# A change to a kernel

A Trainium2 kernel in raw Bass. Each change is traced through the code before it is run; then its result is given, and at the end why.

## The inputs

From the reference program:

~~~python
kernel_name = 'mk_gnn_ffn_d2_gnn_r8_1ed52c'
~~~

The reference program's inputs, by name, type and shape:

~~~text
x: float32 [6250, 256]
src: int32 [106250]
dst: int32 [106250]
edge_weight: float32 [106250]
L0_gnn_W6: float32 [256, 256]
L0_gnn_b6: float32 [256]
L0_gnn_W7: float32 [256, 256]
L0_gnn_b7: float32 [256]
L0_gnn_Wp: float32 [256, 256]
L0_gnn_bp: float32 [256]
L0_ffn_Wr: float32 [256, 8]
L0_ffn_br: float32 [8]
L0_ffn_W1: float32 [8, 256, 512]
L0_ffn_b1: float32 [8, 512]
L0_ffn_W2: float32 [8, 512, 256]
L0_ffn_b2: float32 [8, 256]
L0_ffn_gamma: float32 [256]
L0_ffn_beta: float32 [256]
L1_gnn_W1: float32 [256, 256]
L1_gnn_b1: float32 [256]
L1_gnn_W2: float32 [256, 256]
L1_gnn_b2: float32 [256]
L1_ffn_gate_w: float32 [256, 8]
L1_ffn_gate_b: float32 [8]
L1_ffn_w1: float32 [8, 256, 1024]
L1_ffn_b1: float32 [8, 1024]
L1_ffn_w2: float32 [8, 1024, 256]
L1_ffn_b2: float32 [8, 256]
~~~

## The kernel

This version passes the check below. Parts that the changes do not touch are left out, as marked.

~~~python
import concourse.bass as bass
from concourse import mybir
from contextlib import ExitStack
N = 6250
D = 256
NE = 106250
P = 128
NT = -(-N // P)
NP = NT * P
LAST = N - (NT - 1) * P
U = 7
VR = 4
RL = 4 * U
GROUPS = ((0, 2), (2, 4), (4, 5), (5, 6), (6, 7))
NI = NT // U
KC = D // P
# ... lines 17 to 24 left out
NGR = NC // Q
AHEAD = 4
# ... lines 27 to 34 left out
FIRST, LAP = 6, 12
assert FIRST + LAP * NI + 4 + U <= NBT
NG = -(-NE // (P * P)) * P // Q
BK = 4
# ... lines 39 to 48 left out
GT = U * P
EM = E1 + 1
DG = D + EM
DONE = [max(0, ((g - 7) * 242) >> 10) for g in range(NGR)]
READY = [min([g for g in range(NGR) if DONE[g] > t], default=NGR) for t in range(NT)]
TAIL = min(t for t in range(NT) if READY[t] + AHEAD >= NGR)
EARLY = {READY[t] + AHEAD: t for t in range(TAIL)}
# ... lines 56 to 58 left out
class Count:
# ... lines 60 to 65 left out
    def now(self, back=0):
        v = self.base + self.k - back
        return v if self.i is None else v + self.per * self.i
# ... lines 69 to 76 left out
def gnn_ffn(nc, x, src, dst, edge_weight, W6, b6, W7, b7, Wp, bp, Wr, br, W1a, b1a, W2a, b2a, gamma, beta,
            G1, g1, G2, g2, gate_w, gate_b, w1, b1, w2, b2, out):
    f32, i32, u32, i16, bf16 = (mybir.dt.float32, mybir.dt.int32, mybir.dt.uint32, mybir.dt.int16, mybir.dt.bfloat16)
    ALU, ACT, AX, ENG = mybir.AluOpType, mybir.ActivationFunctionType, mybir.AxisListType, mybir.EngineType
    def ts(t, w):
        return bass.ds(t * w, w)
# ... lines 83 to 94 left out
    with ctx:
# ... lines 96 to 99 left out
        X = sb("X", [P, NT * D])
        ACC = sb("ACC", [P, (NT + 1) * D])
        WORK = sb("WORK", [P, 14912])
# ... lines 103 to 106 left out
        XIN = sb("XIN", [P, U * D])
        XT = sb("XT", [P, U * D])
        WA = sb("WA", [P, KC * D])
        WBC = sb("WBC", [P, 2 * KC * D])
        BA = sb("BA", [P, D])
        BB = sb("BB", [P, D])
        BC = sb("BC", [P, D])
        GAM = sb("GAM", [P, D])
        BET = sb("BET", [P, D])
        IDN = sb("IDN", [P, P])
# ... lines 117 to 124 left out
        VALID = sb("VALID", [P, NT])
        MV = sb("MV", [P, NT * 2])
        RS = sb("RS", [P, NT])
        SD = sb("SD", [P, NT])
        DINV = sb("DINV", [P, NT])
        ST7 = sb("ST7", [P, U * 6])
        MV7 = sb("MV7", [P, U * 2])
# ... lines 132 to 138 left out
        DIX = sb("DIX", [P, Q])
# ... lines 140 to 143 left out
        B7C = sb("B7C", [P, KC])
# ... lines 145 to 147 left out
        EPSL = sb("EPSL", [P, 1])
# ... lines 149 to 163 left out
        PS = [PSA[:, b * 512:(b + 1) * 512] for b in range(8)]
# ... lines 165 to 189 left out
        WB, WC = WBC[:, 0:KC * D], WBC[:, KC * D:2 * KC * D]
# ... lines 191 to 199 left out
        META = WORK[:, 3 * U * D:3 * U * D + 2 * EC]
        EWO = XT
        GMIN, GMAX = XIN[:, 0:NG], XIN[:, NG:2 * NG]
        EXF = XIN[0:1, 2 * NG:3 * NG + 1]
        SPT = XIN[0:1, 2 * EC - NG:2 * EC].bitcast(i32)
# ... lines 205 to 215 stand in the diff
        REDO, REDO_T, REDO_Y = FT0[0], FT0[1], STAGED[0]
        SCALED = [WORK[:, 9984 + k * D:9984 + (k + 1) * D] for k in range(3)]
        HIDDEN = [WORK[:, 10752 + k * D:10752 + (k + 1) * D] for k in range(3)]
        SQUARES = WORK[:, 11520:11520 + D]
        BOUND = WORK[0:1, RS_ * Q * ROW1 + NPW:RS_ * Q * ROW1 + NPW + NGR]
        LATE = WORK[0:1, RS_ * Q * ROW1 + NPW + NGR:RS_ * Q * ROW1 + NPW + NGR + 2]
# ... lines 222 to 248 left out
        LG, SQD = WORK[:, GZ:GZ + NT * EM], [WORK[:, GZ + NT * EM + k * D:GZ + NT * EM + (k + 1) * D] for k in range(2)]
# ... lines 250 to 254 left out
        s_x, s_e, s_w, s_par = sem("x_loaded"), sem("edges_loaded"), sem("weights_loaded"), sem("parameters_loaded")
# ... lines 256 to 268 left out
        s_vb, s_sb = sem("variances_of_batch"), sem("deviations_of_batch")
# ... lines 270 to 274 left out
        s_free, s_tick = sem("groups_summed"), sem("ticks")
        s_row = [sem(f"rows_gathered_{q}") for q in range(RS_)]
        s_rx = [sem(f"first_rows_gathered_{q}") for q in range(PX)]
        s_sel, s_mx = sem("selection_ready"), sem("selection_more")
        s_p, s_pe = sem("sums_ready"), sem("sums_more")
        s_vx, s_sums = sem("further_window_steps"), sem("layer_summed")
        s_ri, s_rr = sem("wide_group_indices"), sem("wide_group_rows")
        s_rp, s_rs = sem("wide_group_products"), sem("wide_group_roots")
# ... lines 283 to 285 left out
        s_u2, s_rd = sem("second_product"), sem("rows_redone")
        s_u3, s_h7, s_d3, s_a3 = sem("third_up"), sem("third_hidden"), sem("third_product"), sem("third_added")
        s_xn, s_xb = sem("node_sums_begun"), sem("node_sums_biased")
        s_u5, s_a5, s_u6, s_a6 = sem("fifth_product"), sem("fifth_taken"), sem("sixth_product"), sem("sixth_added")
        s_nrv, s_own = sem("length_scales_ready"), sem("own_rows_loaded")
        s_tt, s_ft = sem("sums_transposed"), sem("transposed_sums_copied")
# ... lines 292 to 311 left out
        s_dv = sem("vector_steps")
# ... lines 313 to 338 left out
        def by_block(v):
            return v.rearrange("p (c n) -> p c n", c=KC)
        def window_count(engine, g):
            return nc.values_load_multi_w_load_instructions(
                EXTRA[0:1, bass.ds(g, 1)], engines=(engine,), min_val=0, max_val=NP // W,
                skip_runtime_bounds_check_because="a count of windows of nodes")[1][0]
        def stage(t):
            s = t % (2 * U)
# ... lines 347 to 354 stand in the diff
            return PS[5 if t <= TAIL else t - TAIL + 1][:, 0:D]
# ... lines 356 to 368 stand in the diff
            return PS[4 + n % 2][:, 0:D]
        def slot_g(n):
            return PS[6][:, n * EM:(n + 1) * EM]
        def gate_of(j):
# ... lines 373 to 377 left out
            return counts_of(v, j).rearrange("p (e s) -> p s e", e=E1)
        def chosen_of(v, j):
            return slots_of(v, j)[:, 1:U * (GROUPS[j][1] - GROUPS[j][0]) + 1, :]
        def ends_of(v, j, s):
# ... lines 382 to 389 stand in the diff
            engine.dma_start(into[:, 0:nb * P].rearrange("p (k j) -> p k j", j=P),
                             edges[0:nb * blk].rearrange("(k p j) -> p k j", p=P, j=P)).then_inc(s_e, 16)
            engine.dma_start(into[0:rr, nb * P:nb * P + P],
                             edges[nb * blk:nb * blk + rr * P].rearrange("(p j) -> p j", j=P)).then_inc(s_e, 16)
            engine.dma_start(into[rr:rr + 1, nb * P:nb * P + tail],
                             edges[nb * blk + rr * P:NE].rearrange("(p j) -> p j", p=1)).then_inc(s_e, 16)
        @block.sync
        def _(sp):
            full = NT - 1
# ... lines 399 to 406 left out
            def store_table(k, tab):
                for i in range(NI):
                    b = i % 2
                    for u in range(U):
                        t = U * i + u
                        sp.wait_ge(s_put, NT * k + t + 1)
                        sp.dma_start(tab[t * P:(t + 1) * P, 0:D], sums(t) if k >= TAB3 else stage(t)).then_inc(s_st[b], 16)
                    if i:
                        sp.wait_ge(s_st[1 - b], stores_before(k, 1 - b) + 16 * U * ((i - 1) // 2 + 1))
                        sp.sem_inc(s_stg, U)
                sp.wait_ge(s_st[0], stores_before(k, 0) + 16 * U * 4)
                sp.sem_inc(s_stg, U)
            def tile_landed(k, t):
                sp.wait_ge(s_st[t % 2], stores_before(k, t % 2) + 16 * (t // 2 + 1))
                sp.sem_inc(s_stg, 1)
            def store_tiles(k, tab):
# ... lines 423 to 433 left out
                sp.sem_inc(s_stg, NT - TAIL)
            redone = sp.alloc_register("redone_rows")
            sp.reg_mov(redone, 1)
            def store_redone(tab):
                with sp.If(window_count(ENG.SP, NG + 1) > 0):
                    with sp.Fori(0, NT) as t:
                        sp.wait_ge(s_rd, sp.snap(redone))
                        sp.sem_inc(s_tick, 1)
                        sp.dma_start(tab[ts(t, P), 0:D], REDO_Y).then_inc(s_rs, 16)
# ... lines 443 to 447 left out
            sp.dma_start(WA[:, :].rearrange("p (k d) -> p k d", k=KC),
                         W6.rearrange("(k p) d -> p k d", p=P)).then_inc(s_w, 16)
# ... lines 450 to 457 left out
            with nc.allow_non_contiguous_dma(reason="256 elements, once"):
                sp.dma_start(B7C[:, :], b7.rearrange("(c p) -> p c", p=P)).then_inc(s_par, 16)
# ... lines 460 to 476 left out
            def load_rows_again():
                sp.wait_ge(s_free, 4 + 2 * ROUND)
                sp.dma_start(X[:, 0:PXT * D].rearrange("p (t d) -> p t d", d=D),
                             x[0:PXT * P, :].rearrange("(t p) d -> p t d", p=P)).then_inc(s_x, 16)
            store_tiles(TAB2, tab2)
            store_redone(tab2)
            sp.wait_ge(s_sums, 1)
# ... lines 484 to 489 stand in the diff
                skip_runtime_bounds_check_because="an argmax over the experts")
            for k, e in enumerate(chosen):
                sp.dma_start(W1S[:, k * KC * F0:(k + 1) * KC * F0].rearrange("p (k f) -> p k f", k=KC),
                             W1a[bass.ds(e, 1), :, :].rearrange("e (k p) f -> p (e k) f", p=P)).then_inc(s_fw, 16)
                with nc.allow_non_contiguous_dma(reason="512 elements, once"):
                    sp.dma_start(B1S[:, k * FC0:(k + 1) * FC0],
                                 b1a[bass.ds(e, 1), :].rearrange("e (f p) -> p (e f)", p=P)).then_inc(s_fw, 16)
            for k, e in enumerate(chosen):
                sp.dma_start(W2S[:, k * FC0 * D:(k + 1) * FC0 * D].rearrange("p (k f) -> p k f", k=FC0),
                             W2a[bass.ds(e, 1), :, :].rearrange("e (k p) f -> p (e k) f", p=P)).then_inc(s_fl, 16)
                sp.dma_start(B2P[:, k * D:(k + 1) * D], b2a[bass.ds(e, 1), :].to_broadcast([P, D])).then_inc(s_fl, 16)
            for sb_t, dr in ((WA[:, :], G1), (WG, G2)):
                sp.dma_start(sb_t.rearrange("p (k d) -> p k d", k=KC)[:, :, 0:D],
                             dr.rearrange("(k p) d -> p k d", p=P)).then_inc(s_w, 16)
            for sb_t, dr in ((BA, g1), (BB, g2)):
                sp.dma_start(sb_t[:, :], dr.rearrange("(a d) -> a d", a=1).to_broadcast([P, D])).then_inc(s_w, 16)
# ... lines 506 to 509 left out
            for t in range(NT):
                if t:
                    sp.wait_ge(s_own, 16 * t)
                if t >= BK:
                    sp.wait_ge(s_free, 4 + 3 * NGR + t - BK + RS_ + 2)
                sp.dma_start(FT[t % BK], tab4[t * P:(t + 1) * P, :]).then_inc(s_own, 16)
# ... lines 516 to 529 left out
            sp.dma_start(out[full * P:N, :], X[0:LAST, full * D:NT * D]).then_inc(s_out, 16)
            sp.wait_ge(s_tt, 4 * NT)
            load_expert(0)
            for k in range(RL // U):
                sp.wait_ge(s_sct[k], 16 * U * len(range(k, NI, RL // U)))
# ... lines 535 to 546 left out
        def _(po):
# ... lines 548 to 582 left out
            def hold(semaphore, value):
                po.wait_ge(semaphore, value)
                po.sem_inc(s_tick, 1)
            turn = po.alloc_register("wide_turn")
# ... lines 587 to 665 left out
        def _(pe):
# ... lines 667 to 715 left out
            pe.wait_ge(s_w, 16)
            more, turn = pe.alloc_register("more_windows"), pe.alloc_register("wide_rows")
# ... lines 718 to 741 left out
            def gate_step(g):
                n, turn = divmod(g, 3)
# ... lines 744 to 747 left out
            def early_turn(layer, t):
                pe.wait_ge(s_free, 4 + NGR * layer + READY[t])
                if 0 < t <= TAIL:
                    pe.wait_ge(s_ft, NT * layer + t)
                for c in range(KC):
                    last = pe.transpose(early_f(t)[:, c * P:(c + 1) * P], sums(t)[:, c * P:(c + 1) * P], IDN[:, :])
                last.then_inc(s_tt, 1)
# ... lines 755 to 761 left out
            def early_product(layer, t):
                pe.wait_ge(s_ft, NT * layer + t + 1)
                if 0 < t <= TAIL:
                    if layer:
                        pe.wait_ge(s_a5, t)
# ... lines 767 to 772 stand in the diff
                    for c in range(KC):
                        last = pe.transpose(PS[0][:, c * P:(c + 1) * P], REDO[:, c * P:(c + 1) * P], IDN[:, :])
                    last.then_inc(s_pe, 1)
                    pe.reg_add(more, more, 1)
                    pe.wait_ge(s_mx, pe.snap(more))
                    tile_product(layer, PS[1][:, 0:D], REDO_T).then_inc(s_pe, 1)
                    pe.reg_add(more, more, 1)
            def sum_edges(layer):
                for g in range(NGR):
                    wait_rows(pe, layer, g)
                    if layer == 0:
                        pe.wait_ge(s_scl, g + 1)
                    else:
                        pe.wait_ge(s_sel, NGR * (layer - 1) + g + 1)
# ... lines 787 to 802 stand in the diff
                            pe.wait_ge(s_rr, pe.snap(turn))
                            pe.nop()
                            pe.reg_add(turn, turn, 16 * Q)
                            with pe.Fori(0, extra):
                                pe.wait_ge(s_mx, pe.snap(more))
# ... lines 808 to 860 stand in the diff
                    pe.matmul(PS[5][:, c:c + 1], RUN[k][:, c * P:(c + 1) * P], ONE[:, 0:1], start=(k == 0), stop=False)
                last = pe.matmul(PS[5][:, c:c + 1], ONE[:, :], NEG, start=False, stop=True)
            last.then_inc(s_tot, 1)
            pe.wait_ge(s_par, 144)
# ... lines 865 to 869 left out
            def turn_row(t):
                i, u = divmod(t, U)
                pe.wait_ge(s_xin, t + 1)
                if t >= BK:
                    pe.wait_ge(s_xt, t - BK + 1)
# ... lines 875 to 878 left out
            def up_products(i):
                pe.wait_ge(s_xt, U * (i + 1))
                for q in range(NU):
                    fe, hf = q // 2, q % 2
# ... lines 883 to 890 left out
            def down_products(i):
                pe.wait_ge(s_hid, NU * (i + 1) - 2)
                for u in range(U):
# ... lines 894 to 896 left out
                    if t >= BK:
                        pe.wait_ge(s_od, t - BK + 1)
# ... lines 899 to 918 left out
            pe.wait_ge(s_w, 112)
# ... lines 920 to 922 left out
            def positions(j):
                a, b = 0, E1 * (U * (GROUPS[j][1] - GROUPS[j][0]) + 1)
                if j:
                    pe.wait_ge(s_pos, j)
                pe.wait_ge(s_oh, j + 1)
# ... lines 928 to 939 stand in the diff
                for c in range(KC):
                    last = pe.matmul(slot_6(t), FT[t % BK][:, c * P:(c + 1) * P], WG[:, c * DG:(c + 1) * DG],
                                     start=(c == 0), stop=(c == KC - 1))
                last.then_inc(s_u6, 1)
# ... lines 944 to 948 left out
            def turn_block(e, r):
                k, rows = e % 2, min(P, CAP - r * P)
                if r >= BK:
                    pe.wait_ge(s_1x, RB * e + r - BK + 1)
# ... lines 953 to 960 left out
            for e in range(E1):
# ... lines 962 to 974 left out
                for r in range(RB):
# ... lines 976 to 978 left out
                    if e or r >= BK:
                        pe.wait_ge(s_1y, RB * e + r - BK + 1)
# ... lines 981 to 994 left out
        def _(ac):
            full = NT - 1
# ... lines 997 to 999 left out
            ac.dma_start(X[:, 0:full * D].rearrange("p (t d) -> p t d", d=D),
                         x[0:full * P, :].rearrange("(t p) d -> p t d", p=P)).then_inc(s_x, 16)
            ac.dma_start(X[0:LAST, full * D:NT * D], x[full * P:N, :]).then_inc(s_x, 16)
            ac.wait_ge(s_const, 14)
            def deviation_of_batch(i, n):
                ac.wait_ge(s_vb, NI * n + i + 1)
                ac.activation(SD[:, U * i:U * (i + 1)].rearrange("p (t a) -> p t a", a=1),
                              MV[:, 2 * U * i:2 * U * (i + 1)].rearrange("p (t c) -> p t c", c=2)[:, :, 1:2],
                              ACT.Sqrt, bias=EPSL[:, :]).then_inc(s_sb, 1)
            def normalise_first(t):
                if t >= 2 * U and t % U == 0:
                    ac.wait_ge(s_stg, t - U)
                ac.activation(stage(t), X[:, t * D:(t + 1) * D], ACT.Identity, bias=NMR[:, t:t + 1],
                              scale=RS[:, t:t + 1]).then_inc(s_put, 1)
# ... lines 1014 to 1035 left out
            def roots(g):
                h = slice(Q * (g % 4), Q * (g % 4 + 1))
                ac.wait_ge(s_prd, g + 1)
                ac.activation(DRT[:, h], PRD[:, h], ACT.Sqrt, bias=EPSD[:, :]).then_inc(s_dr, 1)
            def scale_selection(g):
                ac.wait_ge(s_nm, g + 1)
                for j in range(Q):
# ... lines 1043 to 1055 stand in the diff
                if 2 <= t < TAIL + 2:
                    ac.wait_ge(s_stg, NT * TAB2 + t - 1)
                ac.activation(staged(TAB2, t), early_p(t), ACT.Relu).then_inc(s_put, 1)
            for g in range(3):
# ... lines 1060 to 1076 left out
            turn = ac.alloc_register("wide_turn")
            ac.reg_mov(turn, 1)
            with ac.If(window_count(ENG.Activation, NG) > 0):
                with ac.Fori(0, NGR) as g:
                    with ac.If(window_count(ENG.Activation, g) > 0):
                        ac.wait_ge(s_rp, ac.snap(turn))
                        ac.activation(DRT[:, 0:Q], PRD[:, 0:Q], ACT.Sqrt, bias=EPSD[:, :]).then_inc(s_rs, 1)
# ... lines 1084 to 1086 left out
            def clear_sums():
                for first, end in ((0, U), (U, NT + 1)):
                    ac.activation(ACC[:, first * D:end * D], ZERO[:, :].to_broadcast([P, (end - first) * D]), ACT.Copy)\
                        .then_inc(s_accz, 1)
            ac.wait_ge(s_sums, 1)
            clear_sums()
# ... lines 1093 to 1118 stand in the diff
            ac.activation(SM[0:1, 48:56], SM[0:1, 40:48], ACT.Exp, bias=SM[0:1, 3:4]).then_inc(s_x1, 1)
            ac.wait_ge(s_e1, 3)
            ac.activation(SM[0:1, 113:114], SM[0:1, 112:113], ACT.Exp).then_inc(s_x1, 1)
            def copy_rows(i):
# ... lines 1123 to 1127 left out
            def gelus(i):
                for q in range(NU):
                    fe, hf = q // 2, q % 2
                    ac.wait_ge(s_up, NU * i + q + 1)
                    ac.activation(H0[:, fe * GT + hf * (GT // 2):fe * GT + (hf + 1) * (GT // 2)],
                                  PS[q % 4][:, 0:GT // 2], ACT.Gelu, bias=B1S[:, fe:fe + 1]).then_inc(s_hid, 1)
            def deviation_of_tiles(n, u0, u1):
                ac.wait_ge(s_v7, n)
                ac.activation(NR7[:, u0:u1].rearrange("p (u a) -> p u a", a=1),
                              MV7[:, 2 * u0:2 * u1].rearrange("p (u c) -> p u c", c=2)[:, :, 1:2],
                              ACT.Sqrt, bias=EPSL[:, :]).then_inc(s_d7, 1)
# ... lines 1139 to 1149 left out
            def shift_node(t):
                ac.wait_ge(s_xn, t + 1)
                x_t = X[:, t * D:(t + 1) * D]
                ac.activation(x_t, x_t, ACT.Identity, bias=NMR[:, t:t + 1]).then_inc(s_xb, 1)
            def length(t):
# ... lines 1155 to 1157 left out
                ac.activation(NRV[:, t:t + 1], SSQ[:, t:t + 1], ACT.Sqrt).then_inc(s_nr, 1)
            def stage_scaled(t):
# ... lines 1160 to 1162 left out
                ac.activation(staged(TAB4, t), HIDDEN[t % 3], ACT.Copy, scale=NRV[:, t:t + 1]).then_inc(s_put, 1)
# ... lines 1164 to 1182 left out
            with ac.If(window_count(ENG.Activation, NG + 1) > 0):
                with ac.Fori(0, NT):
                    ac.wait_ge(s_rp, ac.snap(turn))
                    ac.activation(DRT[:, 0:1], PRD[:, 0:1], ACT.Sqrt).then_inc(s_rs, 1)
                    ac.reg_add(turn, turn, 1)
                ac.nop()
            ac.wait_ge(s_sums, 3)
            clear_sums()
# ... lines 1191 to 1197 stand in the diff
                    ac.wait_ge(s_vb, NI * 3 + t - 1)
                ac.activation(SQD[t % 2], X[:, t * D:(t + 1) * D], ACT.Square, bias=LG[:, t * EM + E1:(t + 1) * EM],
                              accum_out=SSQ[:, t:t + 1]).then_inc(s_vb, 1)
                if t % U == U - 1:
                    i = t // U
                    ac.wait_ge(s_vb, NI * 3 + t + 1)
                    ac.activation(SD[:, U * i:U * (i + 1)], SSQ[:, U * i:U * (i + 1)], ACT.Sqrt, bias=EPSL[:, :],
                                  scale=1.0 / D).then_inc(s_sb, 1)
            def normalise(t):
# ... lines 1207 to 1211 left out
                ac.activation(RING[t % RL][:, 0:D], X[:, t * D:(t + 1) * D], ACT.Identity, bias=NMR[:, t:t + 1],
                              scale=RS[:, t:t + 1]).then_inc(s_nrm, 1)
# ... lines 1214 to 1217 left out
            for n in range(NT + KC):
# ... lines 1219 to 1221 left out
                ac.activation(XG[n % 2], slot_n(n), ACT.Copy).then_inc(s_lc, 1)
            ac.wait_ge(s_gate, NT + KC + 1)
            ac.activation(LG, PS[6][:, 0:NT * EM], ACT.Copy).then_inc(s_lc, 1)
            for c in range(KC):
                ac.activation(WG[:, c * DG + D:(c + 1) * DG], slot_g(NT + c), ACT.Copy).then_inc(s_lc, 1)
            ac.activation(GSUM[:, :], slot_g(NT + KC), ACT.Copy).then_inc(s_lc, 1)
# ... lines 1228 to 1264 left out
        def _(ve):
            def settle():
                ve.wait_ge(s_dv, dve.now())
            def hold(semaphore, value):
                ve.wait_ge(semaphore, value)
                ve.sem_inc(s_tick, 1)
# ... lines 1271 to 1339 left out
            for b in range(NBT):
# ... lines 1341 to 1356 left out
                i, turn = divmod(b - FIRST - LAP - 2, LAP)
# ... lines 1358 to 1383 left out
            z, zd, zx, zr, zw = (register(name, value) for name, value in (
# ... lines 1385 to 1445 left out
            def chained(ins):
                ins.then_inc(s_vx, 1)
                ve.reg_add(zx, zx, 1)
                hold(s_vx, ve.snap(zx))
            def window_of(g):
                return firsts[g // RS_][g % RS_]
            def redo_products(layer):
                with ve.Fori(0, NT) as t:
                    chained(ve.tensor_copy(REDO, ACC[:, ts(t, D)]))
                    ve.sem_inc(s_mx, 1)
# ... lines 1456 to 1458 left out
                    ve.sem_inc(s_mx, 1)
# ... lines 1460 to 1462 left out
                        redo_lengths(t)
                    else:
                        chained(ve.tensor_scalar(REDO_Y, PS[1][:, 0:D], 0.0, None, ALU.max))
                    ve.sem_inc(s_rd, 1)
# ... lines 1467 to 1472 stand in the diff
                chained(ve.tensor_tensor(REDO_T, REDO_Y, REDO_Y, ALU.mult))
                chained(ve.tensor_reduce(PRD[:, 0:1], REDO_T, AX.X, ALU.add))
                ve.sem_inc(s_rp, 1)
                hold(s_rs, ve.snap(zr))
                ve.reg_add(zr, zr, 1)
                chained(ve.tensor_scalar(DRI[:, 0:1], DRT[:, 0:1], 1e-12, None, ALU.max))
                chained(ve.reciprocal(DRI[:, 0:1], DRI[:, 0:1]))
# ... lines 1480 to 1486 stand in the diff
                    with ve.Fori(0, NGR) as g:
                        extra = window_count(ENG.DVE, g)
                        with ve.If(extra > 0):
                            base = a_node(first_node(g))
                            chained(ve.tensor_copy(IDX[:, :], edges(SRC, g)))
                            ve.sem_inc(s_ri, 1)
# ... lines 1493 to 1500 left out
                            with ve.Fori(0, extra) as e:
# ... lines 1502 to 1505 left out
                                ve.sem_inc(s_mx, 1)
                                hold(s_pe, ve.snap(z))
                                ve.reg_add(z, z, 1)
                                ve.reg_add(zu, zu, D)
                                chained(add_half(0, True, a_tile(ve.snap(zl))))
                                chained(add_half(0, False, a_tile(ve.snap(zu))))
                                ve.reg_mov(zx_next, zl)
# ... lines 1513 to 1518 stand in the diff
                ve.sem_inc(s_sums, 1)
            def wide_norms(g, base, extra):
                d = DIE[:, 0:Q]
                chained(select(SELD, edges(REL, g)))
                chained(degrees_of(DEGS, SELD, base))
# ... lines 1524 to 1534 left out
                ve.sem_inc(s_rp, 1)
# ... lines 1536 to 1615 left out
            def sum_edges(layer, between, tail=None):
                def choose(g):
                    if layer == 1:
                        for j in range(Q):
                            c = Q * g + j
                            last = ve.tensor_scalar(SEL[g % NS][:, j * P:(j + 1) * P], PLACES, DST[:, c:c + 1],
                                                    NRM[:, c:c + 1], ALU.is_equal, ALU.mult)
                        last.then_inc(s_sel, 1)
                    else:
                        place(SEL[g % NS], edges(DST, g)).then_inc(s_sel, 1)
                number_places()
                for g in range(AHEAD):
                    load_spots(g)
                    choose(g)
                for g in range(NGR):
                    spot = spots_of(g)
                    if layer != 2 and not g:
                        ve.wait_ge(s_accz, 3 if layer == 1 else 5)
                    ve.wait_ge(s_p, NGR * layer + g + 1)
                    add_sums(g % 4, spot).then_inc(s_free, 1)
                    if g + AHEAD < NGR:
                        load_spots(g + AHEAD)
                        choose(g + AHEAD)
                    between(g)
                    ve.wait_ge(s_free, 4 + NGR * layer + g + 1)
                if tail:
                    tail()
                wide_groups(layer)
# ... lines 1644 to 1651 left out
            def wide_degrees():
                with ve.If(window_count(ENG.DVE, NG) > 0):
                    with ve.Fori(0, NGR) as g:
                        extra = window_count(ENG.DVE, g)
                        with ve.If(extra > 0):
# ... lines 1657 to 1659 left out
                            with ve.Fori(0, extra) as e:
                                chained(ve.tensor_scalar(DRX[:, :], DRX[:, :], float(W), None, ALU.subtract))
                                chained(select(SDG[:, 0:Q * W], DRX[:, :]))
                                ve.sem_inc(s_dmx, 1)
# ... lines 1664 to 1683 left out
            ve.sem_inc(s_din, 1)
# ... lines 1685 to 1709 left out
            def add_bias(t):
                if t < NT:
                    x_t = X[:, t * D:(t + 1) * D]
                    step(ve.tensor_tensor(x_t, x_t, BC[:, :], ALU.add))
# ... lines 1714 to 1721 stand in the diff
                step(ve.reciprocal(RS[:, U * i:U * (i + 1)], SD[:, U * i:U * (i + 1)]))
                settle()
                if i == NI - 1:
                    step(ve.tensor_tensor(RSL, RS[:, NT - 1:NT], VALID[:, NT - 1:NT], ALU.mult))
                    settle()
            def add_to_mean(t):
                scale = RSL if t == NT - 1 else RS[:, t:t + 1]
                if t >= 2:
                    ve.wait_ge(s_dv, summed[t - 2])
# ... lines 1731 to 1767 stand in the diff
            settle()
            step(ve.tensor_tensor(RSM, RSM, VALID[:, :], ALU.mult))
            settle()
            ve.tensor_reduce(NEG, RSM, AX.X, ALU.add).then_inc(s_run, 1)
            ve.wait_ge(s_tot, 1)
            ve.tensor_scalar(MNT[:, :], PS[5][:, 0:KC], 1.0 / N, None, ALU.mult).then_inc(s_mean, 1)
            def row(a, w=1):
                return SM[0:1, a:a + w]
            def softmax(logits, exps, probs, top, neg, total, turn):
# ... lines 1777 to 1779 left out
                ve.wait_ge(s_x1, turn)
# ... lines 1781 to 1857 left out
            def finish(i, n, u0, u1):
# ... lines 1859 to 1865 left out
                for u in range(u0, u1):
                    x_t = X[:, (U * i + u) * D:(U * i + u + 1) * D]
# ... lines 1868 to 1908 left out
            def begin_node(t):
                if t < NT:
                    x_t = X[:, t * D:(t + 1) * D]
                    ve.scalar_tensor_tensor(x_t, x_t, OPR[:, t:t + 1], BB[:, :], ALU.mult, ALU.add).then_inc(s_xn, 1)
            def hidden(t):
# ... lines 1914 to 2049 left out
            for t in range(NT):
# ... lines 2051 to 2054 left out
                x_t, lg_t = X[:, t * D:(t + 1) * D], LG[:, t * EM:(t + 1) * EM]
# ... lines 2056 to 2126 left out
~~~

## The check

Each version is built for the chip and then run in the instruction-level simulator with its race detector on. The run must end, and the outputs must be finite and agree with the reference within bounds. A version can fail by a data race, a semaphore race, a deadlock, NaN or inf, wrong values, a read of memory that it has not written, or a refusal by the build. The simulator fills memory that was never written with NaN and refuses most reads of bytes that still belong to an earlier tile. The race detector takes semaphore waits and drains, with what follows from them, as order. Queue order serves between TensorE's matmuls and transposes, except in the row-tile case below; on another engine it does not order a compute instruction's write after an earlier compute instruction's read, whatever the distance. It also counts as data races, when nothing orders them, two engines on one PSUM bank and 32-partition quadrant, reads included; two matmuls from different row tiles of one tiling mode into one bank and quadrant; and two Pool instructions in which different Q7 cores both read or both write the same 16 partitions, the cores being counted from each operand's start partition. A wait on an engine's compute instruction covers its earlier compute instructions. Most reads of SBUF or PSUM bytes last written under another tensor's name are refused, padding included.

## Change 1, to the kernel above

~~~diff
--- before.py
+++ after.py
@@ -205,11 +205,11 @@
         INT, PART = XIN[:, 0:EC].bitcast(i32), XT[:, 0:EC]
         TT = WORK[:, 0:2 * U * D]
         TU = WORK[:, 2 * U * D:3 * U * D]
-        H7T = [WORK[:, 5376 + k * KC * GT:5376 + (k + 1) * KC * GT] for k in range(2)]
         HID = [XIN, XT]
-        RUN, RSM = [XIN[:, k * D:(k + 1) * D] for k in range(2)], XIN[:, 2 * D:2 * D + NT]
-        RSL, NEG = XIN[:, 3 * D:3 * D + 1], XIN[:, 3 * D + 1:3 * D + 2]
-        SFT = [WORK[:, 8960 + k * KC * GT:8960 + (k + 1) * KC * GT] for k in range(2)]
+        FT1 = [WORK[:, 8320 + k * D:8320 + (k + 1) * D] for k in range(2)]
+        H7T = [WORK[:, 8832 + k * D:8832 + (k + 1) * D] for k in range(2)]
+        RUN, RSM = [WORK[:, 13312 + k * D:13312 + (k + 1) * D] for k in range(2)], WORK[:, 13824:13824 + NT]
+        RSL, NEG = WORK[:, 13888:13889], WORK[:, 13889:13890]
         FT = [WORK[:, 8960 + k * D:8960 + (k + 1) * D] for k in range(BK)]
         FT0 = [XT[:, 2 * Q * P + k * D:2 * Q * P + (k + 1) * D] for k in range(2)]
         STAGED = [XIN[:, 3 * Q * P:3 * Q * P + D], BB[:, :], SEL[4][:, 0:D]]
@@ -347,8 +347,6 @@
             return TT[:, s * D:(s + 1) * D]
         def sums(t):
             return ACC[:, t * D:(t + 1) * D]
-        def turned(n):
-            return 2 if n == 1 else BK
         def early_f(t):
             return PS[4 if t <= TAIL else t - TAIL - 1][:, 0:D]
         def early_p(t):
@@ -356,13 +354,13 @@
         def staged(k, t):
             return (SCALED if k == TAB4 else STAGED)[t % 2 if t < TAIL + 2 else 2]
         def early_ft(layer, t):
-            return (FT if layer else FT0)[t % 2]
+            return (FT0, FT1, FT)[layer][t % 2]
+        def early_d(t):
+            return PS[6 if t < TAIL else (4, 0, 1)[t - TAIL]][:, 0:D]
         def stores_before(k, b):
             return 16 * sum(((NT + 1 - b) // 2 if j in (TAB2, TAB4) else U * (4, 3)[b]) for j in range(k))
-        def slot_f(t, n):
-            return PS[8 - turned(n) + t % turned(n)][:, 0:D]
-        def slot_p(t):
-            return PS[t % BK][:, 0:D]
+        def slot_f(t):
+            return PS[BK + t % BK][:, 0:D]
         def slot_6(t):
             return PS[t % 3][:, 0:DG]
         def slot_n(n):
@@ -382,8 +380,6 @@
             return slots_of(v, j)[:, s:s + 1, :]
         def group_of(i):
             return [i0 <= i < i1 for i0, i1 in GROUPS].index(True)
-        def slot_d(t):
-            return PS[3 + t % 3][:, 0:D]
         def load_edges(engine, into, edges):
             nb, blk = NE // (P * P), P * P
             rr, tail = (NE - nb * blk) // P, NE % P
@@ -484,6 +480,13 @@
             for sb_t, dr in ((WB, W7), (WC, Wp)):
                 sp.dma_start(sb_t.rearrange("p (k d) -> p k d", k=KC),
                              dr.rearrange("(k p) d -> p k d", p=P)).then_inc(s_w, 16)
+            with sp.If(window_count(ENG.SP, NG + 1) > 0):
+                sp.wait_ge(s_rd, sp.snap(redone))
+                sp.sem_inc(s_tick, 1)
+                sp.dma_start(X[:, 0:full * D].rearrange("p (t d) -> p t d", d=D),
+                             x[0:full * P, :].rearrange("(t p) d -> p t d", p=P)).then_inc(s_rs, 16)
+                sp.dma_start(X[0:LAST, full * D:NT * D], x[full * P:N, :]).then_inc(s_rs, 16)
+                sp.reg_add(redone, redone, 1)
             sp.wait_ge(s_ex, 1)
             _, chosen = nc.values_load_multi_w_load_instructions(
                 EXI[0:1, 0:2], engines=(ENG.SP,), min_val=0, max_val=E0 - 1,
@@ -767,6 +770,40 @@
                     else:
                         pe.wait_ge(s_put, NT * TAB2 + t)
                 tile_product(layer, early_p(t), early_ft(layer, t)).then_inc(s_u5 if layer else s_u2, 1)
+            def up_third(into, turned_rows):
+                for fo in range(KC):
+                    for c in range(KC):
+                        last = pe.matmul(into[:, fo * P:(fo + 1) * P], WB[:, c * D + fo * P:c * D + (fo + 1) * P],
+                                         turned_rows[:, c * P:(c + 1) * P], start=(c == 0), stop=(c == KC - 1))
+                return last
+            def down_third(into, hidden):
+                for c in range(KC):
+                    last = pe.matmul(into, hidden[:, c * P:(c + 1) * P], WC[:, c * D:(c + 1) * D],
+                                     start=(c == 0), stop=(c == KC - 1))
+                return last
+            def early_up(t):
+                pe.wait_ge(s_ft, NT + t + 1)
+                if 0 < t <= TAIL:
+                    pe.wait_ge(s_h7, t)
+                up_third(early_p(t), FT1[t % 2]).then_inc(s_u3, 1)
+            def early_down(t):
+                pe.wait_ge(s_h7, t + 1)
+                if 0 < t < TAIL:
+                    pe.wait_ge(s_a3, t)
+                down_third(early_d(t), H7T[t % 2]).then_inc(s_d3, 1)
+            def redo_third():
+                with pe.Fori(0, NT):
+                    pe.wait_ge(s_mx, pe.snap(more))
+                    for c in range(KC):
+                        last = pe.transpose(PS[0][:, c * P:(c + 1) * P], REDO[:, c * P:(c + 1) * P], IDN[:, :])
+                    last.then_inc(s_pe, 1)
+                    pe.reg_add(more, more, 1)
+                    pe.wait_ge(s_mx, pe.snap(more))
+                    up_third(PS[1][:, 0:D], REDO_T).then_inc(s_pe, 1)
+                    pe.reg_add(more, more, 1)
+                    pe.wait_ge(s_mx, pe.snap(more))
+                    down_third(PS[2][:, 0:D], H7T[0]).then_inc(s_pe, 1)
+                    pe.reg_add(more, more, 1)
             def redo_products(layer):
                 with pe.Fori(0, NT):
                     pe.wait_ge(s_mx, pe.snap(more))
@@ -787,16 +824,29 @@
                     product(SEL[g % NS], rows_of(layer, g), g % 4).then_inc(s_p, 1)
                     if layer == 3:
                         gate_step(g)
-                    if layer in (0, 2) and g in EARLY:
+                    if layer < 3 and g in EARLY:
                         early_turn(layer, EARLY[g])
+                    if layer == 1 and g - 1 in EARLY:
+                        early_up(EARLY[g - 1])
+                    if layer == 1 and g - 2 in EARLY:
+                        early_down(EARLY[g - 2])
                     if layer in (0, 2) and g - 1 in EARLY:
                         early_product(layer, EARLY[g - 1])
+                if layer == 1:
+                    early_turn(1, TAIL)
+                    early_down(TAIL - 1)
+                    for t in range(TAIL + 1, NT):
+                        early_turn(1, t)
+                    for t in range(TAIL, NT):
+                        early_up(t)
+                    for t in range(TAIL, NT):
+                        early_down(t)
                 if layer in (0, 2):
                     for t in range(TAIL, NT):
                         early_turn(layer, t)
                     for t in range(TAIL, NT):
                         early_product(layer, t)
-                with pe.If(window_count(ENG.PE, NG + (layer in (0, 2))) > 0):
+                with pe.If(window_count(ENG.PE, NG + (layer < 3)) > 0):
                     with pe.Fori(0, NGR) as g:
                         extra = window_count(ENG.PE, g)
                         with pe.If(extra > 0):
@@ -808,53 +858,18 @@
                                 product(SELX, ROWS[0:Q], 0).then_inc(s_pe, 1)
                                 pe.reg_add(more, more, 1)
                         pe.nop()
+                    if layer == 1:
+                        redo_third()
                     if layer in (0, 2):
                         redo_products(layer)
                     pe.nop()
                 pe.wait_ge(s_sums, layer + 1)
-            def turn_sums(t, n):
-                if t >= turned(n):
-                    pe.wait_ge(s_ft, NT * n + t - turned(n) + 1)
-                for c in range(KC):
-                    last = pe.transpose(slot_f(t, n)[:, c * P:(c + 1) * P], sums(t)[:, c * P:(c + 1) * P], IDN[:, :])
-                last.then_inc(s_tt, 1)
             pe.wait_ge(s_span, 1)
             pe.wait_ge(s_par, 144)
             sum_edges(0)
             pe.wait_ge(s_put, NT * (TAB2 + 1))
+            pe.wait_ge(s_w, 48)
             sum_edges(1)
-            def third_up(i):
-                pe.wait_ge(s_ft, NT + U * (i + 1))
-                for n in range(4 * i, 4 * i + 4):
-                    hf, fo = n // 2 % 2, n % 2
-                    if n >= 3:
-                        pe.wait_ge(s_h7, n - 2)
-                    for c in range(KC):
-                        last = pe.matmul(PS[n % 3][:, 0:GT // 2], WB[:, c * D + fo * P:c * D + (fo + 1) * P],
-                                         SFT[i % 2][:, c * GT + hf * (GT // 2):c * GT + (hf + 1) * (GT // 2)],
-                                         start=(c == 0), stop=(c == KC - 1))
-                    last.then_inc(s_u3, 1)
-            def third_down(i):
-                pe.wait_ge(s_h7, 4 * (i + 1))
-                for u in range(U):
-                    t = U * i + u
-                    if t >= 3:
-                        pe.wait_ge(s_a3, t - 3 + 1)
-                    for c in range(KC):
-                        last = pe.matmul(slot_d(t), H7T[i % 2][:, c * GT + u * P:c * GT + (u + 1) * P],
-                                         WC[:, c * D:(c + 1) * D], start=(c == 0), stop=(c == KC - 1))
-                    last.then_inc(s_d3, 1)
-                    if i + 2 < NI:
-                        turn_sums(t + 2 * U, 1)
-            pe.wait_ge(s_w, 48)
-            for t in range(2 * U):
-                turn_sums(t, 1)
-            third_up(0)
-            for i in range(NI):
-                if i + 1 < NI:
-                    third_up(i + 1)
-                third_down(i)
-            pe.wait_ge(s_a3, NT)
             pe.wait_ge(s_run, 1)
             for c in range(KC):
                 for k in range(2):
@@ -928,12 +943,18 @@
                 pe.matmul(gate_of(j)[:, 256:256 + b - a], TRI[:, :], counts_of(OH, j), start=True, stop=False)
                 pe.matmul(gate_of(j)[:, 256:256 + b - a], ONE[:, :], counts_of(CUM, j), start=False, stop=True)\
                     .then_inc(s_cum, 1)
+            def turn_sums(t):
+                if t >= BK:
+                    pe.wait_ge(s_ft, NT * 3 + t - BK + 1)
+                for c in range(KC):
+                    last = pe.transpose(slot_f(t)[:, c * P:(c + 1) * P], sums(t)[:, c * P:(c + 1) * P], IDN[:, :])
+                last.then_inc(s_tt, 1)
             pe.wait_ge(s_lc, NT + KC + 4)
             for t in range(BK - 1):
-                turn_sums(t, 3)
+                turn_sums(t)
             for t in range(NT):
                 if t + BK - 1 < NT:
-                    turn_sums(t + BK - 1, 3)
+                    turn_sums(t + BK - 1)
                 pe.wait_ge(s_ft, NT * 3 + t + 1)
                 if t >= 3:
                     pe.wait_ge(s_a6, t - 2)
@@ -1043,13 +1064,10 @@
                     part = SEL[g % NS][:, j * P:(j + 1) * P]
                     last = ac.activation(part, part, ACT.Copy, scale=NRM[:, Q * g + j:Q * g + j + 1])
                 last.then_inc(s_scl, 1)
-            def copy_turned(into, t, n):
-                ac.wait_ge(s_tt, NT * n + t + 1)
-                ac.activation(into, by_block(slot_f(t, n)), ACT.Copy).then_inc(s_ft, 1)
             def copy_early(layer, t):
                 ac.wait_ge(s_tt, NT * layer + t + 1)
                 if t >= 2:
-                    ac.wait_ge(s_u5 if layer else s_u2, t - 1)
+                    ac.wait_ge((s_u2, s_u3, s_u5)[layer], t - 1)
                 ac.activation(early_ft(layer, t), early_f(t), ACT.Copy).then_inc(s_ft, 1)
             def rectify(t):
                 ac.wait_ge(s_u2, t + 1)
@@ -1093,26 +1111,33 @@
             ac.wait_ge(s_cnt, 1)
             ac.activation(DINV[:, :], CNT[:, :], ACT.Sqrt).then_inc(s_root, 1)
             ac.wait_ge(s_par, 144)
-            def copy_batch(i):
-                if i >= 2:
-                    ac.wait_ge(s_u3, 4 * (i - 1))
-                for u in range(U):
-                    copy_turned(by_block(SFT[i % 2])[:, :, u * P:(u + 1) * P], U * i + u, 1)
-            for i in range(2):
-                copy_batch(i)
-            for n in range(4 * NI):
-                i, hf, fo = n // 4, n // 2 % 2, n % 2
-                ac.wait_ge(s_u3, n + 1)
-                if i >= 2:
-                    ac.wait_ge(s_d3, U * (i - 1))
-                ac.activation(H7T[i % 2][:, fo * GT + hf * (GT // 2):fo * GT + (hf + 1) * (GT // 2)],
-                              PS[n % 3][:, 0:GT // 2], ACT.Relu, bias=B7C[:, fo:fo + 1]).then_inc(s_h7, 1)
-                if n % 4 == 3 and i >= 2:
-                    deviation_of_batch(i - 2, 1)
-                if n % 4 == 3 and 1 <= i < NI - 1:
-                    copy_batch(i + 1)
-            for i in range(NI - 2, NI):
-                deviation_of_batch(i, 1)
+            def third_hidden(t):
+                ac.wait_ge(s_u3, t + 1)
+                if t >= 2:
+                    ac.wait_ge(s_d3, t - 1)
+                for fo in range(KC):
+                    last = ac.activation(H7T[t % 2][:, fo * P:(fo + 1) * P], early_p(t)[:, fo * P:(fo + 1) * P],
+                                         ACT.Relu, bias=B7C[:, fo:fo + 1])
+                last.then_inc(s_h7, 1)
+            for g in range(NGR):
+                if g in EARLY:
+                    copy_early(1, EARLY[g])
+                if g - 2 in EARLY:
+                    third_hidden(EARLY[g - 2])
+                if g - 4 in EARLY and EARLY[g - 4] % U == U - 1:
+                    deviation_of_batch(EARLY[g - 4] // U, 1)
+            third_hidden(TAIL - 1)
+            for t in range(TAIL, NT):
+                copy_early(1, t)
+            for t in range(TAIL, NT):
+                third_hidden(t)
+            deviation_of_batch(NI - 1, 1)
+            with ac.If(window_count(ENG.Activation, NG + 1) > 0):
+                ac.wait_ge(s_rp, ac.snap(turn))
+                ac.activation(SD[:, :].rearrange("p (t a) -> p t a", a=1),
+                              MV[:, :].rearrange("p (t c) -> p t c", c=2)[:, :, 1:2], ACT.Sqrt, bias=EPSL[:, :])\
+                    .then_inc(s_rs, 1)
+                ac.reg_add(turn, turn, 1)
             ac.wait_ge(s_e1, 1)
             ac.activation(SM[0:1, 24:32], SM[0:1, 16:24], ACT.Exp, bias=SM[0:1, 1:2]).then_inc(s_x1, 1)
             ac.wait_ge(s_e1, 2)
@@ -1191,7 +1216,8 @@
             def copy_last(t):
                 if t >= BK:
                     ac.wait_ge(s_u6, t - BK + 1)
-                copy_turned(by_block(FT[t % BK]), t, 3)
+                ac.wait_ge(s_tt, NT * 3 + t + 1)
+                ac.activation(FT[t % BK], slot_f(t), ACT.Copy).then_inc(s_ft, 1)
             def square(t):
                 ac.wait_ge(s_a6, t + 1)
                 if t >= 2:
@@ -1467,6 +1493,43 @@
                     ve.reg_add(zr, zr, 15)
                     hold(s_rs, ve.snap(zr))
                     ve.reg_add(zr, zr, 1)
+            def redo_third():
+                ve.sem_inc(s_rd, 1)
+                ve.reg_add(zr, zr, 31)
+                hold(s_rs, ve.snap(zr))
+                ve.reg_add(zr, zr, 1)
+                with ve.Fori(0, NT) as t:
+                    x_t = X[:, ts(t, D)]
+                    chained(ve.tensor_copy(REDO, ACC[:, ts(t, D)]))
+                    ve.sem_inc(s_mx, 1)
+                    hold(s_pe, ve.snap(z))
+                    ve.reg_add(z, z, 1)
+                    chained(ve.tensor_copy(REDO_T, PS[0][:, 0:D]))
+                    ve.sem_inc(s_mx, 1)
+                    hold(s_pe, ve.snap(z))
+                    ve.reg_add(z, z, 1)
+                    for fo in range(KC):
+                        chained(ve.tensor_scalar(H7T[0][:, fo * P:(fo + 1) * P], PS[1][:, fo * P:(fo + 1) * P],
+                                                 B7C[:, fo:fo + 1], 0.0, ALU.add, ALU.max))
+                    ve.sem_inc(s_mx, 1)
+                    hold(s_pe, ve.snap(z))
+                    ve.reg_add(z, z, 1)
+                    chained(ve.tensor_tensor(x_t, x_t, BC[:, :], ALU.add))
+                    chained(ve.tensor_tensor(x_t, x_t, PS[2][:, 0:D], ALU.add))
+                    chained(ve.bn_stats(ST7[:, 0:6], x_t))
+                    chained(ve.bn_aggr(MV7[:, 0:2], ST7[:, 0:6]))
+                    chained(ve.tensor_copy(MV[:, ts(t, 2)], MV7[:, 0:2]))
+                ve.sem_inc(s_rp, 1)
+                hold(s_rs, ve.snap(zr))
+                ve.reg_add(zr, zr, 1)
+                chained(ve.reciprocal(RS[:, :], SD[:, :]))
+                chained(ve.tensor_tensor(RSL, RS[:, NT - 1:NT], VALID[:, NT - 1:NT], ALU.mult))
+                for run in RUN:
+                    chained(ve.memset(run, 0.0))
+                with ve.Fori(0, NT - 1) as t:
+                    chained(ve.tensor_copy(DIX[:, 0:1], RS[:, bass.ds(t, 1)]))
+                    chained(ve.scalar_tensor_tensor(RUN[0], X[:, ts(t, D)], DIX[:, 0:1], RUN[0], ALU.mult, ALU.add))
+                chained(ve.scalar_tensor_tensor(RUN[1], X[:, (NT - 1) * D:NT * D], RSL, RUN[1], ALU.mult, ALU.add))
             def redo_lengths(t):
                 chained(ve.tensor_copy(DIX[:, 0:1], DINV[:, bass.ds(t, 1)]))
                 chained(ve.scalar_tensor_tensor(REDO_Y, PS[1][:, 0:D], DIX[:, 0:1], BA[:, :], ALU.mult, ALU.add))
@@ -1480,7 +1543,7 @@
                 chained(ve.tensor_tensor(DRI[:, 0:1], DRI[:, 0:1], DIX[:, 0:1], ALU.mult))
                 chained(ve.tensor_scalar(REDO_Y, REDO_Y, DRI[:, 0:1], None, ALU.mult))
             def wide_groups(layer):
-                with ve.If(window_count(ENG.DVE, NG + (layer in (0, 2))) > 0):
+                with ve.If(window_count(ENG.DVE, NG + (layer < 3)) > 0):
                     if layer in (0, 2):
                         ve.wait_ge(s_put, NT * (TAB4 + 1 if layer else TAB2 + 1))
                         ve.wait_ge(s_stg, NT * (TAB4 + 1 if layer else TAB2 + 1))
@@ -1513,6 +1576,8 @@
                                 ve.reg_mov(zl, zu)
                                 ve.reg_mov(zu, zx_next)
                         ve.nop()
+                    if layer == 1:
+                        redo_third()
                     if layer in (0, 2):
                         redo_products(layer)
                     ve.nop()
@@ -1714,8 +1779,6 @@
                 if t == NT:
                     ve.wait_ge(s_root, 1)
                     step(ve.reciprocal(DINV[:, :], DINV[:, :]))
-            ve.wait_ge(s_x, 48)
-            sum_edges(1, add_bias)
             summed = []
             def scales_of_rows(i):
                 ve.wait_ge(s_sb, NI + i + 1)
@@ -1731,37 +1794,51 @@
                 run = RUN[t % 2]
                 step(ve.scalar_tensor_tensor(run, X[:, t * D:(t + 1) * D], scale, run, ALU.mult, ALU.add))
                 summed.append(dve.now())
-            def row_stats(t):
+            def third_sum(t):
+                ve.wait_ge(s_d3, t + 1)
+                x_t = X[:, t * D:(t + 1) * D]
+                ve.tensor_tensor(x_t, x_t, early_d(t), ALU.add).then_inc(s_a3, 1)
                 ve.wait_ge(s_a3, t + 1)
-                step(ve.bn_stats(ST7[:, t % U * 6:(t % U + 1) * 6], X[:, t * D:(t + 1) * D]))
+                step(ve.bn_stats(ST7[:, t % U * 6:(t % U + 1) * 6], x_t))
             def row_moments(t):
-                return ve.bn_aggr(MV[:, 2 * t:2 * t + 2], ST7[:, t % U * 6:(t % U + 1) * 6])
+                i, u = divmod(t, U)
+                settle()
+                last = ve.bn_aggr(MV[:, 2 * t:2 * t + 2], ST7[:, u * 6:(u + 1) * 6])
+                if u == U - 1:
+                    last.then_inc(s_vb, 1)
+                else:
+                    step(last)
+            def mean_of_batch(t):
+                i, u = divmod(t, U)
+                if i and not u:
+                    scales_of_rows(i - 1)
+                for v in range(2 * u, min(2 * u + 2, U)):
+                    if i:
+                        add_to_mean(U * (i - 1) + v)
+            def third_between(g):
+                add_bias(g)
+                if g - 3 in EARLY:
+                    third_sum(EARLY[g - 3])
+                if g - 4 in EARLY:
+                    row_moments(EARLY[g - 4])
+                if g - 5 in EARLY:
+                    mean_of_batch(EARLY[g - 5])
+            def last_means():
+                mean_of_batch(TAIL - 2)
+                third_sum(TAIL - 1)
+                mean_of_batch(TAIL - 1)
+                row_moments(TAIL - 1)
+                for t in range(TAIL, NT):
+                    third_sum(t)
+                    row_moments(t)
+                scales_of_rows(NI - 1)
+                for t in range(NT - U, NT):
+                    add_to_mean(t)
             for run in RUN:
                 step(ve.memset(run, 0.0))
             settle()
-            for t in range(NT):
-                i, u = divmod(t, U)
-                ve.wait_ge(s_d3, t + 1)
-                x_t = X[:, t * D:(t + 1) * D]
-                ve.tensor_tensor(x_t, x_t, slot_d(t), ALU.add).then_inc(s_a3, 1)
-                if u:
-                    row_stats(t - 1)
-                if u >= 2:
-                    ve.wait_ge(s_dv, dve.now(1))
-                    step(row_moments(t - 2))
-                if u == U - 1:
-                    row_stats(t)
-                    ve.wait_ge(s_dv, dve.now(1))
-                    step(row_moments(t - 1))
-                    settle()
-                    row_moments(t).then_inc(s_vb, 1)
-                if i and not u:
-                    scales_of_rows(i - 1)
-                if i:
-                    add_to_mean(t - U)
-            scales_of_rows(NI - 1)
-            for t in range(NT - U, NT):
-                add_to_mean(t)
+            ve.wait_ge(s_x, 48)
+            sum_edges(1, third_between, last_means)
             means = MV[:, :].rearrange("p (t c) -> p t c", c=2)[:, :, 0:1]
             step(ve.scalar_tensor_tensor(RSM.rearrange("p (t a) -> p t a", a=1), means, -1.0,
                                          RS[:, :].rearrange("p (t a) -> p t a", a=1), ALU.mult, ALU.mult))
~~~

### Trace

1. The diff in its order.
- Aliases: `FT1` = WORK 8320–8831, `H7T` = 8832–9343, `RUN` = 13312–13823, `RSM` = 13824–13872, `RSL` = 13888, `NEG` = 13889. `SFT`, `turned` and `slot_d` go.
- Banks: `early_d` (bank 6, then 4, 0, 1 for the tail); `slot_f` becomes banks 4–7.
- SP: conditional reload of X, on `s_rd`/`s_rs`.
- PE: `up_third`, `down_third`, `early_up`, `early_down`, `redo_third`. Layer 1 now turns, multiplies up and multiplies down inside the edge loop (`s_tt`, `s_u3`, `s_d3`). `turn_sums` serves the last layer only.
- ACT: `third_hidden`, early copies, deviations in the loop, a conditional root on `s_rp`/`s_rs`.
- DVE: `redo_third`, `third_between`, `last_means`; the per-tile loop after the edges goes.

2. Constants. NT = 49, NI = 7, U = 7. Lines 17 to 24, which set Q and NC, are left out, so Q is inferred. `STAGED` needs 3·Q·128 + 256 ≤ 1792, so Q ≤ 4. NE/128 = 830.1 columns, so Q = 4 gives NGR = 208. Q = 2 would give about 416 groups, DONE would pass 49, and the `min` for `TAIL` would find no t. Q = 4 and NGR = 208 hold.

3. The schedule. READY[t] = 7 + ceil(1024(t+1)/242). READY[0] = 12, so key 16 holds tile 0. READY[43] = 194 (1024·44/242 = 186.2, up to 187), key 198. READY[44]: 46080/242 = 190.4, up to 191, so 198, key 202. READY[45]: 47104/242 = 194.6, up to 195, so 202, key 206. READY[46] = 206, and 210 ≥ 208, so TAIL = 46. The tail is tiles 46, 47, 48, which agrees with the three entries of `early_d`.

4. PE order for layer 1. Tile 45 is turned at g = 206 and goes up at g = 207. Its down product would fall at 208, hence `early_down(TAIL - 1)` after the loop. Then come turns 47 and 48, ups 46–48 and downs 46–48. No tile is missed or repeated.

5. ACT order. Tile 45 is copied at 206, and `third_hidden(45)` would fall at 208, hence the explicit call. Deviations 0–5 fall at key + 4 of tiles 6, 13, …, 41; tile 41 has key 189, so the last is at 193. `deviation_of_batch(NI - 1, 1)` follows. All seven occur once.

6. Deadlock in the pipeline? `early_down(45)` waits for `s_h7` ≥ 46, and ACT runs `third_hidden(45)` before `copy_early(1, 46)`. It also waits for `s_a3` ≥ 45, which `third_sum(44)` gives at DVE g = 205. `copy_early(1, 48)` waits for `s_u3` ≥ 47, that is up 46, which needs only copy 46. DVE's `choose(g + AHEAD)` runs before `between(g)`, so PE can reach key + 2 while DVE stands at key + 3. No cycle is found.

7. Bank conflicts? Bank 4 is rewritten by turn t after `s_ft` ≥ 49 + t. Bank 5 is rewritten after `s_h7` ≥ t, bank 6 after `s_a3` ≥ t. Tile 46's down product reuses bank 4 after `s_h7` ≥ 47, which ACT posts after copying 46. Banks 0 and 1 take turns 47 and 48 after `s_free` ≥ 4 + 208 + 208, all sums taken; their downs follow `s_h7`, posted after copies 47 and 48. Ups 47 and 48 use banks 2 and 3 after that same `s_free`. The Trainium skill requires guarding by bank and quadrant, and these waits do it.

8. FT1 and H7T reuse. Copy t waits for `s_u3` ≥ t − 1, so up t−2 has read the slot. `third_hidden(t)` waits for `s_d3` ≥ t − 1, so down t−2 has. Whether other users of WORK overlap 8320–9343 or 13312–13889 during layer 1 depends on left-out lines.

9. DVE order. `third_sum` runs at key + 3, `row_moments` at key + 4, `mean_of_batch` at key + 5.
- Tile 45 (key 206): sum at 209, outside the loop, so `last_means` must do all three. It does.
- Tile 44 (key 202): sum at 205, moments at 206, mean at 207. The loop is `for g in range(NGR)`, so g = 207 is its last trip, and `between(207)` finds `g - 5` = 202 in EARLY and calls `mean_of_batch(44)`.
`last_means` then begins with `mean_of_batch(TAIL - 2)`, which is `mean_of_batch(44)` again. Is this really a repeat?

10. `mean_of_batch(44)`: i = 6, u = 2, v in range(4, 6), so `add_to_mean(39)` and `add_to_mean(40)`. Tile 43 did 37 and 38; tile 45 does 41. Tiles 46–48 never call it, and the closing loop adds 42–48. The needed set is complete without the second call for 44, so tiles 39 and 40 are accumulated twice.

11. What orders the repeat? `add_to_mean(t)` waits for `summed[t - 2]`, then reads and writes `RUN[t % 2]`. First pass: add 39 on RUN[1], add 40 on RUN[0], appended as `summed[39]` and `summed[40]`. After `between(207)` comes only `ve.wait_ge(s_free, 4 + NGR * layer + g + 1)`, met by `add_sums` of g = 207, issued before the first add 39. Then `tail()`: the repeated add 39 waits for `summed[37]`, older than the first add 39. It reads RUN[1], which the first add 39 writes, with no wait covering that write. The repeated add 40 likewise waits only for `summed[38]`.

12. Could something else cover it? At g = 207 `add_bias` does nothing; `third_sum` and `row_moments` stand before `mean_of_batch` in `third_between`, so neither follows the first add 39 with its waits. u = 2 skips `scales_of_rows`, so no `settle()`. `step` is in a left-out part, but its use with `settle()` and with `dve.now()` as the later wait value shows a counted increment and not a wait. The Trainium skill says that the DVE drain does not make a same-engine read-after-write safe without a semaphore. This is unordered on every schedule.

13. Afterwards the list is shifted too: `add_to_mean(41)` waits for `summed[39]`, the first add of 39, not the repeated one that last wrote RUN[1]. `third_sum(45)` stands between with its wait on `s_a3`, an increment of a later DVE instruction, so that place is covered.

14. Remaining places. `redo_third` balances: `zr` moves by 31 + 1 for two DMAs of 16 and by 1 for the root. PE takes three `s_mx` steps per tile and DVE gives three. In `row_moments` `settle()` stands before `bn_aggr`. `third_sum` reads rows biased many groups before, covered by later `s_free` waits. The vector op reading `early_d` has one PSUM input, which is legal.

15. Weighing. The repeated `mean_of_batch(44)` gives an unordered read of RUN after its write, at the end of layer 1, certain in the code. The doubled rows also distort the mean fed to the routing, but that shows only at the output comparison and may be small. The race would be met first. The forecast is a data race on `RUN`; the remaining uncertainty lies in the left-out `step` and in the inferred NGR.

Verdict before the run: it fails with a data race (chance of passing: 9 in 100).

### Result

The version failed with a data race.

~~~text
RaceCondition: Single-core race (core 0)
READ(WORK) without proper synchronization with prior op WRITE(WORK) which is DVE instruction #4038, but this READ is only synchronized with DVE instructions through #4037.
Prior Instruction I-46095 : DVE TensorScalarPtr wait:S[vector_steps]>=1560 out=[dt.float32@WORK_set+13568:[[14912, 128], [1, 256]]] in=[dt.float32@X_set+9984:[[12544, 128], [1, 256]], dt.float32@RS_set+39:[[49, 128], [1, 1]], dt.float32@WORK_set+13568:[[14912, 128], [1, 256]]] op0=AluOpType.mult reverse0=False op1=AluOpType.add reverse1=False apply_transpose=False is_tensor_scalar_addr=False is_scalar_tensor_tensor=True is_tensor_tensor_scan=False negate_second_output=False  update:S[vector_steps]++1
Current Instruction I-46100 : DVE TensorScalarPtr wait:S[vector_steps]>=1560 out=[dt.float32@WORK_set+13568:[[14912, 128], [1, 256]]] in=[dt.float32@X_set+9984:[[12544, 128], [1, 256]], dt.float32@RS_set+39:[[49, 128], [1, 1]], dt.float32@WORK_set+13568:[[14912, 128], [1, 256]]] op0=AluOpType.mult reverse0=False op1=AluOpType.add reverse1=False apply_transpose=False is_tensor_scalar_addr=False is_scalar_tensor_tensor=True is_tensor_tensor_scan=False negate_second_output=False  update:S[vector_steps]++1
~~~

## Trying a fix

Steps 9 to 11 found this fault. The message shows it: `RS_set+39` and `X_set+9984` (39·256) are tile 39, `WORK_set+13568` is `RUN[1]`, and I-46095 and I-46100 both wait for `vector_steps` 1560. The repair drops only `mean_of_batch(TAIL - 2)`, because a wait would leave tiles 39 and 40 counted twice.

~~~diff
--- before.py
+++ after.py
@@ -1825,5 +1825,4 @@
                     mean_of_batch(EARLY[g - 5])
             def last_means():
-                mean_of_batch(TAIL - 2)
                 third_sum(TAIL - 1)
                 mean_of_batch(TAIL - 1)
~~~

Each of the 49 rows is now added once: 0 to 40 in the loop, 41 through `mean_of_batch(TAIL - 1)`, and 42 to 48 at the end. `summed` again has tile t at index t, so each wait covers the last write of its `RUN` slot. The risk is a second fault behind the first: the tail's sums, the new places of `RUN` and `RSM` in WORK during the final reduction, or later reuse of WORK by left-out lines. No such fault shows in the printed code. Chance of passing: 88 in 100.

The patched version passed the check.

The run confirms that, with `mean_of_batch(TAIL - 2)` gone, the order at `RUN` holds and the outputs agree within bounds; the patched version was not run on a chip. The patch cures the fault: it removes the repeated accumulation itself and adds no wait. No overlap and no part of the change is given up. The forecast's risk in left-out lines did not show.

## Why change 1 failed

The deciding rule comes from the check: a DVE read needs a semaphore wait or a drain that covers the earlier DVE write of the same bytes, and queue order is not counted for it. Before the change, `if i: add_to_mean(t - U)` and the closing loop issued each tile once, so `summed[t - 2]` was always the last writer of `RUN[t % 2]`.

On a chip, add 40 stands between the pair, and the skill reports that one intervening DVE op removed the stale read it measured. The doubled tiles 39 and 40 would still corrupt the mean; the effect on the outputs is not run.

The trace in hindsight. The forecast was right, and by the real cause. Steps 9 to 11 decided it.

Step 6 is false in "which needs only copy 46": `early_up(46)` also waits for `s_h7` ≥ 46, since 46 ≤ TAIL. `third_hidden(45)` precedes that copy on ACT, so no cycle follows.

The message settles the doubt about left-out `step`: it shows only an increment on `vector_steps`. Tile 40's repeat and the doubled sums of step 15 were not tested alone; the patched version has neither. Step 2 inferred Q and NGR; step 8 left WORK's other users open, and the patched version raised no complaint there in the simulator.

To carry over. When a software pipeline is folded into an outer loop with a hand-written epilogue, compute each stage's key plus offset against the last trip and list which tiles the epilogue still owes; a repeated tile here both doubled an accumulation and made a list-indexed wait name an older write.
